# A change to a kernel

A Trainium2 kernel in raw Bass. Each change is traced through the code before it is run; then its result is given, and at the end why.

## The inputs

From the reference program:

~~~python
kernel_name = 'mk_seq_preln_d1_jaxref_r8_8492e7'
~~~

The reference program's inputs, by name, type and shape:

~~~text
L0_attn_x: float32 [2, 1024, 128]
L0_attn_h_filter: float32 [4, 128]
L0_attn_g_filter: float32 [4, 128]
L0_attn_h_synth: float32 [4, 128]
L0_attn_g_synth: float32 [4, 128]
L0_attn_norm_gamma: float32 [128]
L0_attn_norm_beta: float32 [128]
L0_ffn_gate_w: float32 [16, 128]
L0_ffn_up_w: float32 [16, 512, 128]
L0_ffn_up_b: float32 [16, 512]
L0_ffn_gw: float32 [16, 512, 128]
L0_ffn_gb: float32 [16, 512]
L0_ffn_down_w: float32 [16, 128, 512]
L0_ffn_down_b: float32 [16, 128]
L0_ffn_sh_gate_w: float32 [256, 128]
L0_ffn_sh_up_w: float32 [256, 128]
L0_ffn_sh_down_w: float32 [128, 256]
~~~

## The kernel

This version passes the check below. Parts that the changes do not touch are left out, as marked.

~~~python
from contextlib import ExitStack
import concourse.bass as bass
from concourse import mybir
ALU = mybir.AluOpType
ACT = mybir.ActivationFunctionType
AX = mybir.AxisListType
F32 = mybir.dt.float32
F16 = mybir.dt.float16
BF16 = mybir.dt.bfloat16
I32 = mybir.dt.int32
U32 = mybir.dt.uint32
U16 = mybir.dt.uint16
P = 128
LN_EPS = 1e-5
ATTN_EPS = 1e-6
HEAD = 8
def wavelet_attention_moe(nc, x, packed, weights, shared, down_b, out):
    NB, SEQ, C = x.shape
    TOK = NB * SEQ
    E, _, KINDS, FT, _ = weights.shape
    SHT = shared.shape[1] // KINDS
    CAP = -(-TOK * 2 // E)
    BLK = TOK // 256
    BPB = BLK // NB
    NT = TOK // P
    N1, N2 = SEQ // 2, SEQ // 4
    ROW = C + E
    GBUF = 7
    CH = CAP // P
    BITS = 30
    AHEAD = 13
    BETWEEN = (2, 2, 2, 2, 2, 2, 1, 1, 1, 1, 1, 1, 1, 0, 0, 0)
    LOW = 14
    HI = 16
    h_rows = nc.dram_tensor("h_rows", [TOK, ROW], F32)
    ctx = ExitStack()
    with ctx:
        ctx.enter_context(nc.allow_low_precision(reason="exact integers"))
        def sb(name, shape, dt=F32):
            return ctx.enter_context(nc.sbuf_tensor(name, shape, dt))
        def sem(name):
            return ctx.enter_context(nc.semaphore(name))
        bank = [ctx.enter_context(nc.psum_tensor(f"bank{i}", [P, 512], F32)) for i in range(8)]
        ident = sb("ident", [P, P])
        same8 = sb("same8", [P, P])
        same8_bf = sb("same8_bf", [P, P], BF16)
        earlier = sb("earlier", [P, P], BF16)
        pick = sb("pick", [P, 8])
        sel_lo = sb("sel_lo", [HI, P])
        token_no = sb("token_no", [P, 2 * P], F16)
        ident_h = sb("ident_h", [P, P], F16)
        digit = sb("digit", [P, HI, 8], F16)
        half_pow = sb("half_pow", [P, NT])
        consts = sb("consts", [P, packed.shape[1]])
# ... lines 55 to 64 left out
        sh_wT = sb("sh_wT", [P, 6, P])
# ... lines 66 to 70 left out
        x1 = sb("x1", [P, NT, C])
# ... lines 72 to 75 left out
        at = [0]
        def carve(n, base=None):
            if base is not None:
                at[0] = base
            a = area[:, at[0]:at[0] + n]
            at[0] += n
            return a
        xn_tok = carve(2048, 0).rearrange("p (i c) -> p i c", i=NT)
        xp = carve(4 * 514).rearrange("p (r b n) -> p r b n", r=2, b=NB)
        l1p = carve(2 * 516).rearrange("p (b n) -> p b n", b=NB)
        h1p = carve(2 * 514).rearrange("p (b n) -> p b n", b=NB)
        r1p = carve(2 * 514).rearrange("p (b n) -> p b n", b=NB)
        h2p = carve(2 * 258).rearrange("p (b n) -> p b n", b=NB)
        ap_ = carve(2 * 258).rearrange("p (b n) -> p b n", b=NB)
        one_hi = carve(2048, 0).bitcast(F16).rearrange("p (n a e) -> p n a e", a=HI, e=8)
        one_lo = carve(2048).bitcast(F16).rearrange("p (n b e) -> p n b e", b=HI, e=8)
        sel = carve(5 * 256).rearrange("p (k n) -> p k n", k=5)
        key = carve(3 * 128).bitcast(U16).rearrange("p (k n) -> p k n", k=3)
        bits = carve(512).bitcast(I32).rearrange("p (k n) -> p k n", k=2)
        carve(128)
        slot_i = carve(3 * 256).bitcast(I32).rearrange("p (k n) -> p k n", k=3)
        slot_h = carve(256).bitcast(F16).rearrange("p (k n) -> p k n", k=2)
        ext = carve(256)
        score2 = carve(256)
        slot_f = score2.bitcast(F16).rearrange("p (k n) -> p k n", k=2)
        xselT = carve(2 * CAP, 4104).rearrange("p (s n) -> p s n", s=2)
        hidden = carve(2 * FT * CAP).rearrange("p (s j n) -> p s j n", s=2, j=FT)
        eo = carve(2 * CH * C).rearrange("p (s c d) -> p s c d", s=2, c=CH)
        flat_hT = hT[:, :, :].rearrange("p i t -> p (i t)")
        flat_hrow = hrow[:, :, :].rearrange("p i t -> p (i t)")
# ... lines 106 to 108 left out
        vT = flat_hrow[:, 512:512 + 4 * 132].rearrange("p (k c) -> p k c", k=4)
        down_b_bc = x_tok
        junk = sb("junk", [P, 3, 256], BF16)
        sgate = sb("sgate", [P, 2, 512])
        SGB = 1024 // CAP
        sgate_e = sgate[:, :, :].rearrange("p t n -> p (t n)").rearrange("p (s n) -> p s n", n=CAP)
        UP_BANKS = [bank[i] for i in (0, 1, 2, 6, 7)]
        def up_bank(q):
            return UP_BANKS[q % len(UP_BANKS)]
        stats = sb("stats", [P, NT, 6])
        mean_var = sb("mean_var", [P, NT, 2])
        var_eps = sb("var_eps", [P, NT])
        rstd = sb("rstd", [P, NT])
        sum_var = sb("sum_var", [P, NT])
        shift = sb("shift", [P, NT])
        cnt = sb("cnt", [P, 8], BF16)
        neg_half8 = sb("neg_half8", [P, P], BF16)
        below = sb("below", [P, 256], BF16)
        search = sb("search", [P, 16])
        sh_hid = sb("sh_hid", [P, 2, 2, 512])
        sh_up = sb("sh_up", [P, 2, 512])
        sh_down = sb("sh_down", [P, 512])
        diag_c = sh_hid[:, :, :, :].rearrange("p s t n -> p (s t n)")[:, 0:10 * P].rearrange("p (k c) -> p k c", k=10)
        squares = sh_down[:, :].rearrange("p (t c) -> p t c", t=4)
        itab = sb("itab", [P, 32])
        itabT = sb("itabT", [HI, 256])
        rows = sb("rows", [P, 2, CH, 8], U32)
        s_x = [sem(f"s_x{h}") for h in range(2 * NB)]
# ... lines 137 to 203 left out
        s_shsil = sem("s_shsil")
        s_shhid = sem("s_shhid")
        s_shout = sem("s_shout")
        s_base = sem("s_base")
        s_store = sem("s_store")
        s_lasthid = sem("s_lasthid")
        s_lastbase = sem("s_lastbase")
        s_pos = sem("s_pos")
        s_posT = sem("s_posT")
        s_hot = sem("s_hot")
        s_tab = sem("s_tab")
        s_itab = sem("s_itab")
        s_itT = sem("s_itT")
        s_itTe = sem("s_itTe")
        s_spread = sem("s_spread")
        s_rows = sem("s_rows")
        s_gath = [sem(f"s_gath{i}") for i in range(GBUF)]
        s_xsT = sem("s_xsT")
        s_xs = sem("s_xs")
# ... lines 223 to 229 left out
        s_dve = sem("s_dve")
# ... lines 231 to 235 left out
        PHASE = ((1, 0), (0, 1), (1, 1), (0, 2))
        TAPS = (((0, 0), (1, 1), (2, 2)), ((3, 1), (4, 2)))
        def tap_sum(f, k):
            return (taps[:, 8 + 4 * f:9 + 4 * f], comb[:, f, 2:3], taps[:, 11 + 4 * f:12 + 4 * f],
                    comb[:, f, 0:1], comb[:, f, 1:2])[k]
        NORMS = [("x", 0), ("x", 1), ("x1", 0), ("x1", 1), ("x1", 2), ("x1", 3)]
        def norm_no(kind, g):
            return NORMS.index((kind, g)) + 1
        def norm_tiles_of(n):
            kind, g = NORMS[n - 1]
            return tiles(g) if kind == "x" else group(g)
        LAST = NT // 4 - 1
        def group(g):
            return slice(4 * g, 4 * g + 4)
        def psum_t(i):
            return bank[i // 4][:, (i % 4) * P:(i % 4 + 1) * P]
        def tiles(b):
            return slice(b * NT // NB, (b + 1) * NT // NB)
        ROUNDS = [b for b in range(BITS - LOW - 2, -1, -2)] + [b for b in range(LOW - 2, -1, -2)]
        PERIOD = 5
        EVEN_BANK = (bank[4], bank[7])
        ROUNDS_HIGH = (BITS - LOW) // 2
        def keys_of(r):
            return key[:, 0 if r < ROUNDS_HIGH else 2, :]
        block = ctx.enter_context(nc.Block())
        @block.sync
        def _(sp):
            def load_x(h):
                sp.dma_start(x_tok[:, 4 * h:4 * h + 4, :].rearrange("p (k r) c -> p k (r c)", r=2),
                             x_v[:, 2 * h:2 * h + 2, :]).then_inc(s_x[h], 16)
            load_x(0)
            load_x(1)
            sp.dma_start(consts[:, :], packed).then_inc(s_const, 16)
            load_x(2)
            load_x(3)
            sp.wait_ge(s_x[3], 16)
            sp.dma_start(sh_wT[:, :, :], shared).then_inc(s_shw, 16)
            for e in range(E):
                sp.dma_start(wT[:, e, :, :, :], weights[e]).then_inc(s_wT[e], 16)
            for b in range(NB):
                sp.wait_ge(s_hna, 1 + b)
                sp.wait_ge(s_hnv, 1 + b)
                sp.wait_ge(s_hrow, 1)
                sp.dma_start(h_v[:, b * BPB:(b + 1) * BPB, :],
                             hrow[:, tiles(b), :].rearrange("p (k r) c -> p k (r c)", r=2)).then_inc(s_hstore, 16)
            sp.dma_start(down_b_bc[:, :, :].rearrange("p e c -> p (e c)"),
                         down_b.rearrange("e c -> (e c)").partition_broadcast(P)).then_inc(s_db_in, 16)
            for n in range(NT // 4):
                if n < LAST:
                    sp.wait_ge(s_base, n + 1)
                else:
                    sp.wait_ge(s_lastbase, 1)
                sp.dma_start(out_v[:, 2 * n:2 * n + 2, :],
                             x1[:, 4 * n:4 * n + 4, :].rearrange("p (k r) c -> p k (r c)", r=2)).then_inc(s_store, 16)
            sp.wait_ge(s_hstore, 16 * NB)
            sp.wait_ge(s_store, 16 * (NT // 4))
            sp.wait_ge(s_scat, 16 * CH * E)
        @block.gpsimd
        def _(pool):
            step = [0]
            def link(ins):
                step[0] += 1
                ins.then_inc(s_pool, 1)
                pool.wait_ge(s_pool, step[0])
            link(pool.memset(ident[:, :], 0.0))
            pool.affine_select(out=ident[:, :], in_=ident[:, :], compare_op=ALU.not_equal, fill=1.0, base=0,
                               pattern=[[-1, P]], channel_multiplier=1).then_inc(s_ident, 1)
            pool.memset(half_pow[:, :], -0.5)
            pool.memset(xp[:, :, :, 0:1], 0.0)
# ... lines 305 to 312 left out
            link(pool.memset(same8[:, :], 1.0))
            link(pool.affine_select(out=same8[:, :], in_=same8[:, :], compare_op=ALU.is_ge, fill=0.0, base=0,
                                    pattern=[[-8, 16], [0, 8]], channel_multiplier=1))
            link(pool.affine_select(out=same8[:, :], in_=same8[:, :], compare_op=ALU.is_ge, fill=0.0, base=7,
                                    pattern=[[8, 16], [0, 8]], channel_multiplier=-1))
            pool.tensor_copy(ident_h[:, :], ident[:, :])
            pool.tensor_copy(same8_bf[:, :], same8[:, :])
            pool.tensor_scalar(neg_half8[:, :], same8[:, :], -0.5, 0.0, ALU.mult, ALU.add)
            pool.memset(cnt[:, 4:6], 0.0)
            pool.memset(cnt[:, 6:7], float(P))
            pool.affine_select(out=earlier[:, :], in_=same8[:, :], compare_op=ALU.is_ge, fill=0.0, base=-1,
                               pattern=[[1, P]], channel_multiplier=-1)
            link(pool.memset(sel_lo[:, :], 1.0))
            link(pool.affine_select(out=sel_lo[:, :], in_=sel_lo[:, :], compare_op=ALU.is_ge, fill=0.0, base=0,
                                    pattern=[[1, P]], channel_multiplier=-8))
            link(pool.affine_select(out=sel_lo[:, :], in_=sel_lo[:, :], compare_op=ALU.is_ge, fill=0.0, base=7,
                                    pattern=[[-1, P]], channel_multiplier=8))
            pool.iota(digit[:, :, :], pattern=[[1, HI], [0, 8]], base=0, channel_multiplier=0,
                      allow_small_or_imprecise_dtypes=True)
            pool.iota(token_no[:, :], pattern=[[1, 2], [256, BLK], [0, E]], base=0, channel_multiplier=2,
                      allow_small_or_imprecise_dtypes=True).then_inc(s_masks, 1)
            def norm_scale(n):
                w = norm_tiles_of(n)
                pool.wait_ge(s_stats, n)
                pool.tensor_tensor(rstd[:, w], var_eps[:, w], half_pow[:, w], ALU.pow).then_inc(s_rstd, 1)
            def sum_scale(g):
                pool.wait_ge(s_sq, g + 1)
                link(pool.tensor_scalar(sum_var[:, group(g)], sum_var[:, group(g)], 1.0, LN_EPS, ALU.mult, ALU.add))
                pool.tensor_tensor(sum_var[:, group(g)], sum_var[:, group(g)], half_pow[:, group(g)],
                                   ALU.pow).then_inc(s_sumrstd, 1)
            norm_scale(norm_no("x", 0))
            norm_scale(norm_no("x", 1))
            sum_scale(0)
            sum_scale(1)
            norm_scale(norm_no("x1", 0))
            sum_scale(2)
            norm_scale(norm_no("x1", 1))
            sum_scale(3)
            norm_scale(norm_no("x1", 2))
            norm_scale(norm_no("x1", 3))
            def shared_add(n):
                pool.wait_ge(s_shdn, n + 1)
                for k in range(4):
                    x1_k = x1[:, 4 * n + k, :]
                    last = pool.tensor_tensor(x1_k, sh_down[:, k * P:(k + 1) * P], x1_k, ALU.add)
                last.then_inc(s_base, 1)
            for n in range(LAST):
                for t in range(SHT):
                    pool.wait_ge(s_shsil, SHT * n + t + 1)
                    pool.wait_ge(s_shupe, SHT * n + t + 1)
                    if n >= 2:
                        pool.wait_ge(s_shout, n - 1)
                    for k in range(0, 512, P):
                        last = pool.tensor_tensor(sh_hid[:, n % 2, t, k:k + P], sh_up[:, t, k:k + P], sgate[:, t, k:k + P],
                                                  ALU.mult)
                    last.then_inc(s_shhid, 1)
                if n:
                    shared_add(n - 1)
            shared_add(LAST - 1)
            def gather(e, c):
                g, k = divmod(e, 8)
                if e % 8 == 0 and c == 0:
                    pool.wait_ge(s_rows, g + 1)
                if e >= GBUF and c == 0:
                    pool.wait_ge(s_eo, CH * (e - GBUF + 1))
                pool.indirect_dma_start(out=gath[:, e % GBUF, c, :], out_offset=None, in_=h_rows[:, :],
                                        in_offset=bass.IndirectOffsetOnAxis(ap=rows[:, g, c, k:k + 1], axis=0),
                                        ).then_inc(s_gath[e % GBUF], 16)
            def scatter(e):
                g, k = divmod(e, 8)
                if e == 0:
                    pool.wait_ge(s_store, 16 * (NT // 4))
                else:
                    pool.wait_ge(s_scat, 16 * CH * e)
                for c in range(CH):
                    pool.wait_ge(s_eo, CH * e + c + 1)
                    pool.indirect_dma_start(out=out_rows, in_=eo[:, e % 2, c, :], in_offset=None,
                                            out_offset=bass.IndirectOffsetOnAxis(ap=rows[:, g, c, k:k + 1], axis=0),
                                            compute_op=ALU.add).then_inc(s_scat, 16)
# ... lines 392 to 400 left out
        def weigh(act, e):
            act.wait_ge(s_eb, e + 1)
            for c in range(CH):
                act.activation(eo[:, e % 2, c, :], eo[:, e % 2, c, :], ACT.Copy,
                               scale=gath[:, e % GBUF, c, C + e:C + e + 1]).then_inc(s_eo, 1)
        @block.scalar
        def _(act):
            def diagonals(dst, src, scales):
                for k, scale in enumerate(scales):
                    last = act.activation(dst[:, k, :], src, ACT.Copy, scale=scale)
                last.then_inc(s_diag, 1)
            def norm_tiles(those, dst, src):
                for i in those:
                    last = act.activation(dst(i), src(i), ACT.Identity, bias=shift[:, i:i + 1],
                                          scale=rstd[:, i:i + 1])
                return last
            def norm_x(b):
                act.wait_ge(s_shift, b + 1)
                norm_tiles(range(8 * b + 1, 8 * b + 8, 2), lambda i: xn_tok[:, i, :],
                           lambda i: x_tok[:, i, :]).then_inc(s_xna, 1)
            def keep_xp(b, r):
                act.wait_ge(s_xnT, 2 * b + r + 1)
                act.copy(xp[:, r, b, 1:N1 + 1], bank[2 * b + r][:, :]).then_inc(s_xp, 1)
            act.wait_ge(s_ident, 1)
            act.wait_ge(s_const, 16)
            diagonals(diag[:, 0:4, :], ident[:, :], [taps[:, 4 + k:5 + k] for k in range(4)])
            act.wait_ge(s_gcp, 1)
            act.copy(gate_cT[:, :], bank[6][:, 0:E]).then_inc(s_gc, 1)
            norm_x(0)
            act.wait_ge(s_pad, 1)
# ... lines 431 to 438 left out
            act.wait_ge(s_h1, 1)
            act.copy(h1p[:, 0, 1:N1 + 1], bank[4][:, :]).then_inc(s_h1a, 1)
            diagonals(diag[:, 9:14, :], ident[:, :], [tap_sum(1, k) for k in range(5)])
            diagonals(diag[:, 4:9, :], ident[:, :], [tap_sum(0, k) for k in range(5)])
            act.wait_ge(s_l2, 1)
            act.activation(expf[:, :], l2f[:, :], ACT.Exp).then_inc(s_exp, 1)
            act.wait_ge(s_qvT, 1)
            act.copy(vT[:, :, 0:C], bank[6][:, :].rearrange("p (k c) -> p k c", k=4)).then_inc(s_vT, 1)
            act.wait_ge(s_qvT, 2)
            act.copy(kT[:, :], bank[7][:, :]).then_inc(s_kT, 1)
            diagonals(diag_c[:, 0:5, :], centre[:, :], [tap_sum(0, k) for k in range(5)])
            act.wait_ge(s_attnT, 2)
            act.copy(ap_[:, 1, 1:N2 + 1], bank[7][:, 0:N2]).then_inc(s_apa, 1)
            def keep_odd(b):
                act.wait_ge(s_up2, b + 1)
                act.copy(r1p[:, b, 2:N1 + 2:2], bank[5 + b][:, 0:N2]).then_inc(s_r1a, 1)
            keep_odd(0)
            def square_sum(g):
                act.wait_ge(s_up1, g + 1)
                if g:
                    act.wait_ge(s_sq, g)
                for i in range(4 * g, 4 * g + 4):
                    last = act.activation(squares[:, i % 4, :], psum_t(i), ACT.Square, scale=C ** -0.5, accum_out=sum_var[:, i:i + 1])
                last.then_inc(s_sq, 1)
            def features(those):
                act.wait_ge(s_shift, norm_no("x1", those[0] // 4))
                return norm_tiles(those, lambda i: hrow[:, i, 0:C], lambda i: x1[:, i, :])
            def keep_x1T(g):
                act.wait_ge(s_x1Tp, g + 1)
                act.copy(x1T[:, g % 2, :], bank[6 + g % 2][:, :]).then_inc(s_x1T, 1)
            def keep_hT(g):
                act.wait_ge(s_hTp, g + 1)
                act.copy(hT[:, group(g), :].rearrange("p i t -> p (i t)"), bank[6 + g % 2][:, :]).then_inc(s_hT, 1)
            square_sum(0)
            keep_odd(1)
# ... lines 474 to 486 left out
            keep_hT(0)
            def keep_down(n):
                act.wait_ge(s_shout, n + 1)
                if n:
                    act.wait_ge(s_base, n)
                act.copy(sh_down[:, :], bank[4][:, :]).then_inc(s_shdn, 1)
            def count_third(r):
                act.wait_ge(s_cand, r + 1)
                act.activation(below[:, :], keys_of(r), ACT.Sign, bias=search[:, 4:5], scale=-1.0,
                               accum_out=cnt[:, 2:3]).then_inc(s_cnta, 1)
            def keep_shared(n, part):
                t, kind = divmod(part, 2)
                if kind:
                    act.wait_ge(s_shu, SHT * n + t + 1)
                    act.copy(sh_up[:, t, :], bank[2 + t][:, :]).then_inc(s_shupe, 1)
                    return
                if n:
                    act.wait_ge(s_shhid, SHT * (n - 1) + t + 1)
                act.wait_ge(s_shg, SHT * n + t + 1)
                act.activation(sgate[:, t, :], bank[t][:, :], ACT.Silu).then_inc(s_shsil, 1)
            def keep_part(r):
                n, part = divmod(r, PERIOD)
                if part < 4:
                    keep_shared(n, part)
                elif n:
                    keep_down(n - 1)
            for r in range(len(ROUNDS)):
                count_third(r)
                if r:
# ... lines 516 to 518 left out
                if r == PERIOD:
                    features((4 * LAST, 4 * LAST + 1))
                if r == PERIOD + 1:
                    features((4 * LAST + 2,))
                if r == PERIOD + 2:
                    features((4 * LAST + 3,)).then_inc(s_hna, 1)
                if r in (8, 12):
                    keep_hT(r // 4)
            keep_part(len(ROUNDS) - 1)
            keep_down(LAST - 1)
            for part in (0, 2):
                keep_shared(LAST, part)
            for q in range(E * FT):
                e, j = divmod(q, FT)
                act.wait_ge(s_gu, q + 1)
                if q >= SGB:
                    act.wait_ge(s_hid, q - SGB + 1)
                act.activation(sgate_e[:, q % SGB, :], up_bank(q)[:, CAP:2 * CAP], ACT.Silu,
                               bias=biasT[:, 1, j, e:e + 1]).then_inc(s_sil, 1)
# ... lines 538 to 541 left out
        def _(dve):
            step = [0]
            def link(ins):
                step[0] += 1
                ins.then_inc(s_dve, 1)
                dve.wait_ge(s_dve, step[0])
            def row_stats(n, src):
                w = norm_tiles_of(n)
                for i in range(w.start, w.stop):
                    if n <= NB and i % 4 == 0:
                        dve.wait_ge(s_x[i // 4], 16)
                    last = dve.bn_stats(stats[:, i, :], src(i))
                link(last)
                for i in range(w.start, w.stop):
                    last = dve.bn_aggr(mean_var[:, i, :], stats[:, i, :])
                link(last)
                dve.tensor_scalar(var_eps[:, w], mean_var[:, w, 1], LN_EPS, None, ALU.add).then_inc(s_stats, 1)
            def norm_shift(n):
                w = norm_tiles_of(n)
                dve.wait_ge(s_rstd, n)
                dve.scalar_tensor_tensor(shift[:, w], mean_var[:, w, 0], -1.0, rstd[:, w], ALU.mult, ALU.mult).then_inc(s_shift, 1)
            def norm_tiles(those, dst, src):
                for i in those:
                    last = dve.tensor_scalar(dst(i), src(i), rstd[:, i:i + 1], shift[:, i:i + 1], ALU.mult, ALU.add)
                return last
            dve.wait_ge(s_ident, 1)
            dve.tensor_reduce(pick[:, :], ident[:, :].rearrange("p (a e) -> p e a", e=8), AX.X, ALU.add)
            dve.tensor_scalar(centre[:, :], ident[:, :], -1.0 / C, None, ALU.add).then_inc(s_centre, 1)
            tok = lambda i: x_tok[:, i, :]
            row_stats(1, tok)
# ... lines 572 to 594 left out
            def level2(dst, t0, k):
                src = l1p[:, :, k:k + N1:2]
                if k == 0:
                    return dve.tensor_scalar(dst, src, taps[:, t0:t0 + 1], None, ALU.mult)
                return dve.scalar_tensor_tensor(dst, src, taps[:, t0 + k:t0 + k + 1], dst, ALU.mult, ALU.add)
            def add_beta(g):
                dve.tensor_tensor(x_tok[:, group(g), :], x_tok[:, group(g), :],
                                  beta_bc.unsqueeze(1).to_broadcast([P, 4, C]), ALU.add)
            def high1(k):
                r, o = PHASE[k]
                dst, src = h1p[:, 1, 1:N1 + 1], xp[:, r, 1, o:o + N1]
                if k == 0:
                    return dve.tensor_scalar(dst, src, taps[:, 4:5], None, ALU.mult)
                return dve.scalar_tensor_tensor(dst, src, taps[:, 4 + k:5 + k], dst, ALU.mult, ALU.add)
# ... lines 609 to 626 left out
            dve.tensor_tensor(kvz[:, :, 0:C], kv[:, :, 0:C],
                              same8[:, :].unsqueeze(1).to_broadcast([P, NB, P]), ALU.mult).then_inc(s_kvm, 1)
            link(high1(1))
            link(high1(2))
# ... lines 631 to 635 left out
            for b in range(NB):
                dve.tensor_tensor(attn_tok[:, b, :, :].rearrange("p t (h d) -> p t h d", d=HEAD),
                                  nd[b][:, :, 0:C].rearrange("p t (h d) -> p t h d", d=HEAD),
                                  rden[:, b, :, :].unsqueeze(3).to_broadcast([P, N2 // P, C // HEAD, HEAD]),
                                  ALU.mult).then_inc(s_attn, 1)
            high1(3).then_inc(s_h1v, 1)
            dve.wait_ge(s_xna, NB)
# ... lines 643 to 657 left out
            def x1_t(i):
                return x1[:, i, :]
            def block_out(g):
                dve.wait_ge(s_sumrstd, g + 1)
                for i in range(4 * g, 4 * g + 4):
                    last = dve.scalar_tensor_tensor(x1[:, i, :], psum_t(i), sum_var[:, i:i + 1], gamma_bc, ALU.mult, ALU.mult)
                link(last)
                dve.tensor_tensor(x1[:, group(g), :], x1[:, group(g), :], x_tok[:, group(g), :], ALU.add).then_inc(s_x1b, 1)
            def stats_of_x1(g):
                dve.wait_ge(s_x1b, g + 1)
                row_stats(norm_no("x1", g), x1_t)
            add_beta(2)
            add_beta(3)
            def features(g):
                dve.wait_ge(s_shift, norm_no("x1", g))
                norm_tiles(range(4 * g, 4 * g + 4), lambda i: hrow[:, i, 0:C], x1_t).then_inc(s_hnv, 1)
            for g in range(LAST + 1):
# ... lines 675 to 681 left out
            features(2)
            dve.wait_ge(s_rstd, norm_no("x1", LAST))
            dve.wait_ge(s_logit, 1)
            dve.tensor_tensor(logits[:, :].rearrange("p (r e k) -> p r e k", r=2, e=E),
                              bank[4][:, 0:256].rearrange("p (r e k) -> p r e k", r=2, e=E),
                              rstd[:, :].rearrange("p (k r) -> p r k", r=2).unsqueeze(2).to_broadcast([P, 2, E, BLK]),
                              ALU.mult).then_inc(s_scaled, 1)
            norm_shift(norm_no("x1", LAST))
            dve.wait_ge(s_score, 1)
# ... lines 691 to 701 left out
            def raise_thr(bit):
                return dve.scalar_tensor_tensor(thr, reached, float(1 << bit), thr, ALU.mult, ALU.add)
# ... lines 704 to 740 left out
            gt, eq, scan_gt, scan_eq = (sel[:, k, :] for k in range(4))
            slot_gt, slot_eq = slot_f[:, 0, :], slot_f[:, 1, :]
            dve.tensor_scalar(gt, both, found, 0.0, ALU.is_gt, ALU.add, accum_out=cnt[:, 0:1])
            dve.tensor_scalar(eq, both, found, 0.0, ALU.is_equal, ALU.add,
                              accum_out=cnt[:, 1:2]).then_inc(s_cnt, 1)
            dve.wait_ge(s_cnt, len(ROUNDS) + 1)
            dve.tensor_tensor_scan(scan_gt, gt, gt, 0.0, ALU.add, ALU.max)
            link(dve.tensor_tensor_scan(scan_eq, eq, eq, 0.0, ALU.add, ALU.max))
            dve.wait_ge(s_tot, len(ROUNDS) + 1)
            dve.scalar_tensor_tensor(slot_gt, scan_gt, bank[5][:, 510:511], gt, ALU.add, ALU.mult)
            dve.scalar_tensor_tensor(slot_eq, scan_eq, bank[5][:, 511:512], eq, ALU.add, ALU.mult).then_inc(s_pos, 1)
            dve.wait_ge(s_posT, 1)
            link(dve.tensor_scalar(slot_i[:, 0, :].rearrange("p (r k e) -> p r k e", r=2, k=BLK),
                                   bank[5][:, 0:256].rearrange("p (r e k) -> p r k e", r=2, k=BLK),
                                   -1.0, None, ALU.add))
            dve.tensor_scalar(slot_i[:, 1, :], slot_i[:, 0, :], 4, None, ALU.arith_shift_right)
            link(dve.tensor_scalar(slot_i[:, 2, :], slot_i[:, 0, :], HI - 1, None, ALU.bitwise_and))
            link(dve.tensor_copy(slot_h[:, :, :], slot_i[:, 1:3, :]))
            def one_hot(dst, k, g):
                part = slot_h[:, k, :].rearrange("p (n e) -> p n e", e=8)[:, g::2, :]
                return dve.tensor_tensor(dst[:, g::2, :, :], part.unsqueeze(2).to_broadcast([P, NT, HI, 8]),
                                         digit[:, :, :].unsqueeze(1).to_broadcast([P, NT, HI, 8]), ALU.is_equal)
            def times_token(g):
                lo = one_lo[:, g::2, :, :]
                tok_g = token_no[:, :].rearrange("p (n e) -> p n e", e=8)[:, g::2, :]
                return dve.tensor_tensor(lo, lo, tok_g.unsqueeze(2).to_broadcast([P, NT, HI, 8]), ALU.mult)
            def own_expert(g):
                dve.wait_ge(s_tab, g + 1)
                link(dve.tensor_tensor(ext[:, 0:P].rearrange("p (b e) -> p b e", e=8),
                                       bank[6 + g][:, 0:P].rearrange("p (b e) -> p b e", e=8),
                                       pick[:, :].unsqueeze(1).to_broadcast([P, HI, 8]), ALU.mult))
                dve.tensor_reduce(itab[:, g * HI:(g + 1) * HI], ext[:, 0:P].rearrange("p (b e) -> p b e", e=8), AX.X,
                                  ALU.add).then_inc(s_itab, 1)
            def keep_table(g):
                dve.wait_ge(s_itT, g + 1)
                dve.tensor_copy(itabT[:, g * P:(g + 1) * P], bank[5][0:HI, 0:P]).then_inc(s_itTe, 1)
            def slot_rows(g):
                dve.wait_ge(s_spread, g + 1)
                link(dve.tensor_tensor(ext[:, P:2 * P].rearrange("p (g e a) -> p g e a", g=CH, e=8),
                                       bank[5][:, P:2 * P].rearrange("p (g a e) -> p g e a", g=CH, e=8),
                                       pick[:, :].unsqueeze(1).unsqueeze(1).to_broadcast([P, CH, 8, 8]), ALU.mult))
                dve.tensor_reduce(rows[:, g, :, :].rearrange("p c e -> p (c e)"),
                                  ext[:, P:2 * P].rearrange("p (m a) -> p m a", a=8), AX.X, ALU.add).then_inc(s_rows, 1)
            link(one_hot(one_lo, 1, 0))
            times_token(0)
            one_hot(one_hi, 0, 0).then_inc(s_hot, 1)
            link(one_hot(one_lo, 1, 1))
            own_expert(0)
            times_token(1)
            keep_table(0)
            one_hot(one_hi, 0, 1).then_inc(s_hot, 1)
            slot_rows(0)
            for t in range(SHT):
                dve.wait_ge(s_shsil, SHT * LAST + t + 1)
                dve.wait_ge(s_shu, SHT * LAST + t + 1)
                dve.tensor_tensor(sh_hid[:, LAST % 2, t, :], bank[2 + t][:, :], sgate[:, t, :], ALU.mult).then_inc(s_lasthid, 1)
            own_expert(1)
            keep_table(1)
            slot_rows(1)
            def keep_x(e):
                dve.wait_ge(s_xsT, e + 1)
                if e >= 2:
                    dve.wait_ge(s_gu, FT * (e - 1))
                dve.tensor_copy(xselT[:, e % 2, :], bank[5][:, 0:CAP]).then_inc(s_xs, 1)
            def add_bias(e):
                dve.wait_ge(s_dn, e + 1)
                if e >= 2:
                    dve.wait_ge(s_scat, 16 * CH * (e - 1))
                dve.tensor_tensor(eo[:, e % 2, :, :], bank[3 + e % 2][:, 0:CAP].rearrange("p (c d) -> p c d", c=CH),
                                  down_b_bc[:, e, :].unsqueeze(1).to_broadcast([P, CH, C]), ALU.add).then_inc(s_eb, 1)
            dve.wait_ge(s_shout, LAST + 1)
            last_x1 = x1[:, group(LAST), :].rearrange("p i c -> p (i c)")
            dve.wait_ge(s_base, LAST)
            dve.tensor_tensor(last_x1, bank[4][:, :], last_x1, ALU.add).then_inc(s_lastbase, 1)
            dve.wait_ge(s_db_in, 16)
            keep_x(0)
            for q in range(E * FT):
                e, j = divmod(q, FT)
                dve.wait_ge(s_sil, q + 1)
                if e >= 2:
                    dve.wait_ge(s_dn, e - 1)
                dve.scalar_tensor_tensor(hidden[:, e % 2, j, :], up_bank(q)[:, 0:CAP], biasT[:, 0, j, e:e + 1],
                                         sgate_e[:, q % SGB, :], ALU.add, ALU.mult).then_inc(s_hid, 1)
                if j == 1 and e > 0:
                    add_bias(e - 1)
# ... lines 826 to 829 left out
        def _(pe):
            pe.wait_ge(s_ident, 1)
            def stay_warm(n, spare):
                for _ in range(n):
                    pe.matmul(spare[:, 0:P], ident[:, :], ident[:, :], start=True, stop=True)
# ... lines 835 to 838 left out
            def turn_xn(b, r):
                pe.wait_ge((s_xnv, s_xna)[r], b + 1)
                for k in range(BPB):
                    last = pe.transpose(bank[2 * b + r][:, k * P:(k + 1) * P], xn_tok[:, 2 * (b * BPB + k) + r, :],
                                        ident[:, :])
                last.then_inc(s_xnT, 1)
            def analyse_high(k):
                r, o = PHASE[k]
                return pe.matmul(bank[4][:, :], diag[:, k, :], xp[:, r, 0, o:o + N1], start=(k == 0), stop=(k == 3))
# ... lines 848 to 857 left out
            def place(n, t):
                blk, par = divmod(4 * n + t, 2)
                return blk // BPB, par, (blk % BPB) * P, bank[n][:, t * P:(t + 1) * P]
            def add_xn(n):
                pe.wait_ge(s_xp, 2 * (n // 2) + 2)
                for t in range(4):
                    b, par, m0, dst = place(n, t)
                    pe.matmul(dst, xp[:, par, b, m0 + 1:m0 + 1 + P], ident[:, :], start=(t == 0), stop=False,
                              is_transpose=True, skip_group_check=True)
            def synth(n, those, band, d0):
                for t in those:
                    b, par, m0, dst = place(n, t)
                    for k, o in TAPS[par]:
                        last = pe.matmul(dst, band[:, b, m0 + o:m0 + o + P], diag_c[:, d0 - 4 + k, :], start=False,
                                         stop=(d0 == 4 and o == 2), skip_group_check=True)
                return last
            def synth2_high(n, those=range(4)):
                pe.wait_ge((s_h1a, s_h1v)[n // 2], 1)
                pe.wait_ge(s_diag, 2)
                synth(n, those, h1p, 9)
            def synth2_low(n):
                pe.wait_ge(s_diag, 5)
                pe.wait_ge(s_r1v, n // 2 + 1)
                pe.wait_ge(s_r1a, n // 2 + 1)
                synth(n, range(4), r1p, 4).then_inc(s_up1, 1)
            def synth1_even(b):
                for k, o in TAPS[0]:
                    last = pe.matmul(EVEN_BANK[b][:, 0:N2], diag[:, 9 + k, :], h2p[:, b, o:o + N2], start=(k == 0),
                                     stop=(o == 2))
                last.then_inc(s_up2h, 1)
            def synth1_odd(b, band, d0):
                for k, o in TAPS[1]:
                    last = pe.matmul(bank[5 + b][:, 0:N2], diag[:, d0 + k, :], band[:, b, o:o + N2],
                                     start=(d0 == 9 and k == 3), stop=(d0 == 4 and o == 2), skip_group_check=True)
                return last
# ... lines 893 to 941 left out
            def turn_x1(n):
                pe.wait_ge(s_x1b, n + 1)
                if n >= 2:
                    pe.wait_ge(s_x1T, n - 1)
                for t in range(4):
                    last = pe.transpose(bank[6 + n % 2][:, t * P:(t + 1) * P], x1[:, 4 * n + t, :], ident[:, :])
                last.then_inc(s_x1Tp, 1)
# ... lines 949 to 953 left out
            def features_T(n):
                pe.wait_ge(s_hna, 1)
                if n == 0:
                    pe.wait_ge(s_x1T, LAST + 1)
                if n in (1, 2):
                    pe.wait_ge(s_hnv, n)
# ... lines 960 to 966 left out
            def router(n):
                pe.wait_ge(s_x1T, n + 1)
                for t in range(4):
                    blk, par = divmod(4 * n + t, 2)
                    o = par * P + blk
                    last = pe.matmul(bank[4][:, o:par * P + P:BLK], x1T[:, n % 2, t * P:(t + 1) * P], gate_cT[:, :],
                                     start=True, stop=True)
                return last
            WARM_T = (0, 8, 8, 0)
            WARM_1 = 2
            WARM_I, WARM_E, WARM_S, WARM_L, WARM_C = 0, 0, 6, 3, 10
# ... lines 978 to 991 left out
            def count(n):
                pe.wait_ge(s_cand, n)
                pe.matmul(bank[5][:, 509:512], same8_bf[:, :], cnt[:, 4:7], start=True, stop=False, skip_group_check=True)
                pe.wait_ge(s_cnta, n)
                pe.matmul(bank[5][:, 511:512], neg_half8[:, :], cnt[:, 2:3], start=False, stop=False, skip_group_check=True)
                pe.wait_ge(s_cnt, n)
                pe.matmul(bank[5][:, 509:511], same8_bf[:, :], cnt[:, 0:2], start=False, stop=True,
                          skip_group_check=True).then_inc(s_tot, 1)
            def shared_up(n, t, kind):
                if n:
                    pe.wait_ge((s_shsil, s_shupe)[kind], SHT * (n - 1) + t + 1)
                pe.wait_ge(s_hT, n + 1)
                rhs = hT[:, 4 * n:4 * n + 4, :].rearrange("p i t -> p (i t)")
                pe.matmul(bank[2 * kind + t][:, :], sh_wT[:, 2 * kind + t, :], rhs, start=True,
                          stop=True).then_inc((s_shg, s_shu)[kind], 1)
            def shared_down(n, t):
                if n < LAST:
                    pe.wait_ge(s_shhid, SHT * (n + 1))
                else:
                    pe.wait_ge(s_lasthid, SHT)
                if n:
                    pe.wait_ge(s_shdn, n)
                for k in range(SHT):
                    last = pe.matmul(bank[4][:, t * P:(t + 1) * P], sh_hid[:, n % 2, k, t * P:(t + 1) * P], sh_wT[:, 4 + k, :],
                                     start=(k == 0), stop=(k == SHT - 1))
                if t == 3:
                    last.then_inc(s_shout, 1)
            stay_warm(WARM_C, bank[7])
            pe.wait_ge(s_shw, 16)
            pe.wait_ge(s_score, 1)
            for r in range(len(ROUNDS)):
                count(r + 1)
                n, part = divmod(r, PERIOD)
                if n < LAST and part < 4:
                    shared_up(n, part // 2, part % 2)
                    if n:
# ... lines 1028 to 1030 left out
                if r in (1, 7, 11):
                    features_T(1 + r // 4)
            pe.wait_ge(s_cnt, len(ROUNDS) + 1)
            pe.matmul(bank[5][:, 510:511], earlier[:, :], cnt[:, 0:1], start=True, stop=True)
            pe.matmul(bank[5][:, 511:512], same8_bf[:, :], cnt[:, 0:1], start=True, stop=False)
            pe.matmul(bank[5][:, 511:512], earlier[:, :], cnt[:, 1:2], start=False, stop=True).then_inc(s_tot, 1)
            for t in range(4):
                shared_down(LAST - 1, t)
            pe.wait_ge(s_pos, 1)
            for r in range(2):
                for k in range(2):
                    last = pe.matmul(bank[5][:, r * P:(r + 1) * P], slot_f[:, k, r:256:2], ident_h[:, :], start=(k == 0),
                                     stop=(k == 1))
            last.then_inc(s_posT, 1)
            for t in range(4):
                shared_up(LAST, t // 2, t % 2)
            stay_warm(WARM_I, bank[6])
            def table(g):
                pe.wait_ge(s_hot, g + 1)
                for i in range(NT):
                    n = 2 * i + g
                    last = pe.matmul(bank[6 + g][:, 0:P], one_hi[:, n, :, :].rearrange("p a e -> p (a e)"),
                                     one_lo[:, n, :, :].rearrange("p b e -> p (b e)"), start=(i == 0), stop=(i == NT - 1))
                last.then_inc(s_tab, 1)
            def turn_table(g):
                pe.wait_ge(s_itab, g + 1)
                pe.transpose(bank[5][0:HI, 0:P], itab[:, g * HI:(g + 1) * HI], ident[:, :]).then_inc(s_itT, 1)
            def spread(g):
                pe.wait_ge(s_itTe, g + 1)
                pe.matmul(bank[5][:, P:2 * P], sel_lo[:, :], itabT[:, g * P:(g + 1) * P], start=True,
                          stop=True).then_inc(s_spread, 1)
# ... lines 1062 to 1064 left out
            table(1)
            pe.wait_ge(s_shsil, SHT * (LAST + 1))
            stay_warm(WARM_1, bank[1])
            pe.wait_ge(s_rows, 1)
            turn_table(1)
            spread(1)
            def turn_x(e):
                pe.wait_ge(s_gath[e % GBUF], 16 * CH * (e // GBUF + 1))
                if e == 0:
                    pe.wait_ge(s_rows, 2)
                else:
                    pe.wait_ge(s_xs, e)
                for c in range(CH):
                    last = pe.transpose(bank[5][:, c * P:(c + 1) * P], gath[:, e % GBUF, c, 0:C], ident[:, :])
                last.then_inc(s_xsT, 1)
            LAG = 2
            def down(q):
                e, j = divmod(q, FT)
                pe.wait_ge(s_hid, q + 1)
                if q == FT:
                    pe.wait_ge(s_lastbase, 1)
                if j == 0 and e >= 2:
                    pe.wait_ge(s_eb, e - 1)
                for c in range(CH):
                    last = pe.matmul(bank[3 + e % 2][:, c * P:(c + 1) * P], hidden[:, e % 2, j, c * P:(c + 1) * P],
                                     wT[:, e, 2, j, :], start=(j == 0 and c == 0), stop=(j == FT - 1),
                                     skip_group_check=True)
                if j == FT - 1:
                    last.then_inc(s_dn, 1)
            for t in range(4):
                shared_down(LAST, t)
            turn_x(0)
            for q in range(E * FT):
                e, j = divmod(q, FT)
                if j == 0:
                    pe.wait_ge(s_wT[e], 16)
                    pe.wait_ge(s_xs, e + 1)
                if q >= len(UP_BANKS):
                    pe.wait_ge(s_hid, q - len(UP_BANKS) + 1)
                pe.matmul(up_bank(q)[:, 0:CAP], wT[:, e, 0, j, :], xselT[:, e % 2, :], start=True, stop=True)
                pe.matmul(up_bank(q)[:, CAP:2 * CAP], wT[:, e, 1, j, :], xselT[:, e % 2, :], start=True,
                          stop=True).then_inc(s_gu, 1)
                if q >= LAG:
                    down(q - LAG)
                if j == 2 and e + 1 < E:
                    turn_x(e + 1)
            for q in range(E * FT - LAG, E * FT):
                down(q)
_OUTS = [((2, 1024, 128), 'float32')]
def _laid_out(inputs):
# ... lines 1115 to 1118 left out
    E, F, D = ffn("up_w").shape
# ... lines 1120 to 1132 left out
def kernel(**inputs):
# ... lines 1134 to 1139 left out
    for name, a in _laid_out(inputs).items():
        arrays[f"in_{name}_dram"] = a
        args.append(nc.dram_tensor(f"in_{name}_dram", a.shape, _mybir.dt.from_np(a.dtype), kind="ExternalInput").ap())
    for i, (shape, dtype) in enumerate(_OUTS):
        dt = _mybir.dt.from_np(_np.dtype(dtype))
        args.append(nc.dram_tensor(f"out_{i}_dram", shape, dt, kind="ExternalOutput").ap())
# ... lines 1146 to 1149 left out
~~~

## The check

Each version is built for the chip and then run in the instruction-level simulator with its race detector on. The run must end, and the outputs must be finite and agree with the reference within bounds. A version can fail by a data race, a semaphore race, a deadlock, NaN or inf, wrong values, a read of memory that it has not written, or a refusal by the build. The simulator fills memory that was never written with NaN and refuses most reads of bytes that still belong to an earlier tile.

## Change 1, to the kernel above

~~~diff
--- before.py
+++ after.py
@@ -32,6 +32,7 @@
     BETWEEN = (2, 2, 2, 2, 2, 2, 1, 1, 1, 1, 1, 1, 1, 0, 0, 0)
     LOW = 14
     HI = 16
+    ROUND16 = 1.5 * 2 ** 27
     h_rows = nc.dram_tensor("h_rows", [TOK, ROW], F32)
     ctx = ExitStack()
     with ctx:
@@ -93,7 +94,9 @@
         key = carve(3 * 128).bitcast(U16).rearrange("p (k n) -> p k n", k=3)
         bits = carve(512).bitcast(I32).rearrange("p (k n) -> p k n", k=2)
         carve(128)
-        slot_i = carve(3 * 256).bitcast(I32).rearrange("p (k n) -> p k n", k=3)
+        slot_y = carve(256)
+        slot_s = carve(256)
+        carve(256)
         slot_h = carve(256).bitcast(F16).rearrange("p (k n) -> p k n", k=2)
         ext = carve(256)
         score2 = carve(256)
@@ -115,6 +118,9 @@
         UP_BANKS = [bank[i] for i in (0, 1, 2, 6, 7)]
         def up_bank(q):
             return UP_BANKS[q % len(UP_BANKS)]
+        slots = bank[5][:, 0:256].rearrange("p (r e k) -> p r k e", r=2, k=BLK)
+        def by_token(v):
+            return v[:, :].rearrange("p (r k e) -> p r k e", r=2, k=BLK)
         stats = sb("stats", [P, NT, 6])
         mean_var = sb("mean_var", [P, NT, 2])
         var_eps = sb("var_eps", [P, NT])
@@ -210,6 +216,7 @@
         s_lastbase = sem("s_lastbase")
         s_pos = sem("s_pos")
         s_posT = sem("s_posT")
+        s_slots = sem("s_slots")
         s_hot = sem("s_hot")
         s_tab = sem("s_tab")
         s_itab = sem("s_itab")
@@ -281,10 +288,10 @@
             sp.dma_start(down_b_bc[:, :, :].rearrange("p e c -> p (e c)"),
                          down_b.rearrange("e c -> (e c)").partition_broadcast(P)).then_inc(s_db_in, 16)
             for n in range(NT // 4):
-                if n < LAST:
+                if n < LAST - 1:
                     sp.wait_ge(s_base, n + 1)
                 else:
-                    sp.wait_ge(s_lastbase, 1)
+                    sp.wait_ge(s_lastbase, n - LAST + 2)
                 sp.dma_start(out_v[:, 2 * n:2 * n + 2, :],
                              x1[:, 4 * n:4 * n + 4, :].rearrange("p (k r) c -> p k (r c)", r=2)).then_inc(s_store, 16)
             sp.wait_ge(s_hstore, 16 * NB)
@@ -327,7 +334,7 @@
                                     pattern=[[1, P]], channel_multiplier=-8))
             link(pool.affine_select(out=sel_lo[:, :], in_=sel_lo[:, :], compare_op=ALU.is_ge, fill=0.0, base=7,
                                     pattern=[[-1, P]], channel_multiplier=8))
-            pool.iota(digit[:, :, :], pattern=[[1, HI], [0, 8]], base=0, channel_multiplier=0,
+            pool.iota(digit[:, :, :], pattern=[[-1, HI], [0, 8]], base=-1, channel_multiplier=0,
                       allow_small_or_imprecise_dtypes=True)
             pool.iota(token_no[:, :], pattern=[[1, 2], [256, BLK], [0, E]], base=0, channel_multiplier=2,
                       allow_small_or_imprecise_dtypes=True).then_inc(s_masks, 1)
@@ -368,7 +375,8 @@
                     last.then_inc(s_shhid, 1)
                 if n:
                     shared_add(n - 1)
-            shared_add(LAST - 1)
+            pool.wait_ge(s_itTe, 1)
+            pool.memset(cnt[:, 7:8], 0.0)
             def gather(e, c):
                 g, k = divmod(e, 8)
                 if e % 8 == 0 and c == 0:
@@ -525,7 +533,8 @@
                 if r in (8, 12):
                     keep_hT(r // 4)
             keep_part(len(ROUNDS) - 1)
-            keep_down(LAST - 1)
+            act.wait_ge(s_posT, 1)
+            act.copy(by_token(slot_s), slots).then_inc(s_slots, 1)
             for part in (0, 2):
                 keep_shared(LAST, part)
             for q in range(E * FT):
@@ -750,12 +759,10 @@
             dve.scalar_tensor_tensor(slot_gt, scan_gt, bank[5][:, 510:511], gt, ALU.add, ALU.mult)
             dve.scalar_tensor_tensor(slot_eq, scan_eq, bank[5][:, 511:512], eq, ALU.add, ALU.mult).then_inc(s_pos, 1)
             dve.wait_ge(s_posT, 1)
-            link(dve.tensor_scalar(slot_i[:, 0, :].rearrange("p (r k e) -> p r k e", r=2, k=BLK),
-                                   bank[5][:, 0:256].rearrange("p (r e k) -> p r k e", r=2, k=BLK),
-                                   -1.0, None, ALU.add))
-            dve.tensor_scalar(slot_i[:, 1, :], slot_i[:, 0, :], 4, None, ALU.arith_shift_right)
-            link(dve.tensor_scalar(slot_i[:, 2, :], slot_i[:, 0, :], HI - 1, None, ALU.bitwise_and))
-            link(dve.tensor_copy(slot_h[:, :, :], slot_i[:, 1:3, :]))
+            link(dve.tensor_scalar(by_token(slot_y), slots, -(HI + 1) / 2, ROUND16, ALU.add, ALU.add))
+            dve.wait_ge(s_slots, 1)
+            link(dve.scalar_tensor_tensor(slot_h[:, 1, :], slot_y[:, :], ROUND16, slot_s[:, :], ALU.subtract,
+                                          ALU.subtract))
             def one_hot(dst, k, g):
                 part = slot_h[:, k, :].rearrange("p (n e) -> p n e", e=8)[:, g::2, :]
                 return dve.tensor_tensor(dst[:, g::2, :, :], part.unsqueeze(2).to_broadcast([P, NT, HI, 8]),
@@ -781,15 +788,21 @@
                                        pick[:, :].unsqueeze(1).unsqueeze(1).to_broadcast([P, CH, 8, 8]), ALU.mult))
                 dve.tensor_reduce(rows[:, g, :, :].rearrange("p c e -> p (c e)"),
                                   ext[:, P:2 * P].rearrange("p (m a) -> p m a", a=8), AX.X, ALU.add).then_inc(s_rows, 1)
+            def add_shared(n, src):
+                x1_n = x1[:, group(n), :].rearrange("p i c -> p (i c)")
+                dve.wait_ge(s_shout, n + 1)
+                dve.tensor_tensor(x1_n, src[:, :], x1_n, ALU.add).then_inc(s_lastbase, 1)
+            dve.tensor_scalar(slot_h[:, 0, :], slot_y[:, :], HI - ROUND16, -1.0 / HI, ALU.add, ALU.mult)
             link(one_hot(one_lo, 1, 0))
             times_token(0)
             one_hot(one_hi, 0, 0).then_inc(s_hot, 1)
             link(one_hot(one_lo, 1, 1))
             own_expert(0)
+            keep_table(0)
+            slot_rows(0)
             times_token(1)
-            keep_table(0)
             one_hot(one_hi, 0, 1).then_inc(s_hot, 1)
-            slot_rows(0)
+            add_shared(LAST - 1, bank[4])
             for t in range(SHT):
                 dve.wait_ge(s_shsil, SHT * LAST + t + 1)
                 dve.wait_ge(s_shu, SHT * LAST + t + 1)
@@ -808,10 +821,7 @@
                     dve.wait_ge(s_scat, 16 * CH * (e - 1))
                 dve.tensor_tensor(eo[:, e % 2, :, :], bank[3 + e % 2][:, 0:CAP].rearrange("p (c d) -> p c d", c=CH),
                                   down_b_bc[:, e, :].unsqueeze(1).to_broadcast([P, CH, C]), ALU.add).then_inc(s_eb, 1)
-            dve.wait_ge(s_shout, LAST + 1)
-            last_x1 = x1[:, group(LAST), :].rearrange("p i c -> p (i c)")
-            dve.wait_ge(s_base, LAST)
-            dve.tensor_tensor(last_x1, bank[4][:, :], last_x1, ALU.add).then_inc(s_lastbase, 1)
+            add_shared(LAST, bank[7])
             dve.wait_ge(s_db_in, 16)
             keep_x(0)
             for q in range(E * FT):
@@ -1009,10 +1019,10 @@
                     pe.wait_ge(s_shhid, SHT * (n + 1))
                 else:
                     pe.wait_ge(s_lasthid, SHT)
-                if n:
+                if 0 < n < LAST:
                     pe.wait_ge(s_shdn, n)
                 for k in range(SHT):
-                    last = pe.matmul(bank[4][:, t * P:(t + 1) * P], sh_hid[:, n % 2, k, t * P:(t + 1) * P], sh_wT[:, 4 + k, :],
+                    last = pe.matmul(bank[7 if n == LAST else 4][:, t * P:(t + 1) * P], sh_hid[:, n % 2, k, t * P:(t + 1) * P], sh_wT[:, 4 + k, :],
                                      start=(k == 0), stop=(k == SHT - 1))
                 if t == 3:
                     last.then_inc(s_shout, 1)
@@ -1081,8 +1091,6 @@
             def down(q):
                 e, j = divmod(q, FT)
                 pe.wait_ge(s_hid, q + 1)
-                if q == FT:
-                    pe.wait_ge(s_lastbase, 1)
                 if j == 0 and e >= 2:
                     pe.wait_ge(s_eb, e - 1)
                 for c in range(CH):
@@ -1099,6 +1107,8 @@
                 if j == 0:
                     pe.wait_ge(s_wT[e], 16)
                     pe.wait_ge(s_xs, e + 1)
+                if q == len(UP_BANKS) - 1:
+                    pe.wait_ge(s_lastbase, 2)
                 if q >= len(UP_BANKS):
                     pe.wait_ge(s_hid, q - len(UP_BANKS) + 1)
                 pe.matmul(up_bank(q)[:, 0:CAP], wT[:, e, 0, j, :], xselT[:, e % 2, :], start=True, stop=True)
~~~

### Trace

1. Hunks in order.
- `ROUND16 = 1.5 * 2 ** 27`: a new constant.
- `slot_i` (768 words) becomes `slot_y`, `slot_s` and a 256-word gap; later offsets are unchanged.
- `slots` is a view of `bank[5][:, 0:256]`; `by_token` is a view helper.
- New semaphore `s_slots`.
- Sync: stores n=2 and n=3 wait for `s_lastbase` 1 and 2.
- Pool: `digit` becomes -1, -2, ..., -16.
- Pool: `shared_add(LAST - 1)` is removed; a wait on `s_itTe` and a memset of `cnt[:, 7:8]` are added.
- ScalarE: `keep_down(LAST - 1)` is removed; a copy from `slots` to `slot_s` after `s_posT` is added, incrementing `s_slots`.
- VectorE: the integer digit split is replaced by fp32 rounding; it reads `slots` and `slot_s`, and writes `slot_y` and `slot_h`.
- VectorE: `add_shared` is new; `keep_table(0)` and `slot_rows(0)` move earlier; `add_shared(LAST - 1, bank[4])` is added.
- VectorE: the last add reads `bank[7]`.
- TensorE: `shared_down(LAST)` writes `bank[7]` and drops its `s_shdn` wait.
- TensorE: the `s_lastbase` wait leaves `down` and becomes `s_lastbase >= 2` at q=4.

2. Constants. x has shape 2×1024×128, so TOK=2048, NT=16, LAST=3, BLK=8. `token_no` holds 256 columns = 2·8·E, so E=16 and CAP=256, CH=2. SHT = 6/3 = 2 from `sh_wT`, taking KINDS=3.

3. Who touches `bank[5][:, 0:256]` after the change? TensorE writes it in the slot matmuls and ends with `last.then_inc(s_posT, 1)`. Two readers now follow:
- ScalarE: `act.wait_ge(s_posT, 1)`, then `act.copy(by_token(slot_s), slots).then_inc(s_slots, 1)`.
- VectorE: `dve.wait_ge(s_posT, 1)`, then `link(dve.tensor_scalar(by_token(slot_y), slots, -(HI + 1) / 2, ROUND16, ALU.add, ALU.add))`.
Both cover all 128 partitions of bank 5, so all four quadrants.

4. Does any line order these two reads? VectorE's `dve.wait_ge(s_slots, 1)` stands after the `tensor_scalar` that reads `slots`, not before it. It guards the following read of `slot_s`, not the read of `slots` before it. ScalarE has no wait on `s_dve`. Its earlier waits, in `keep_part(14)` and `count_third(14)`, concern `s_shout`, `s_base` and `s_cand`, all raised before VectorE reaches `s_posT`. ROUNDS has 8 + 7 = 15 entries, so `keep_part(14)` is n=2, part=4, that is `keep_down(1)`. ScalarE finishes that and parks on `s_posT`. VectorE, after `s_pos`, parks on the same semaphore. One increment releases both engines into the same bank.

5. Is a read against a read a fault? The Trainium skill, page "PSUM — Partial Sum Buffer", states that two different engines on one bank and quadrant at once raise a collision error, ScalarE read with VectorE read included, and that colliding readers mostly get wrong data. It asks for a semaphore guard per bank and quadrant. The pair of step 4 has no guard, and this holds on every schedule. It is a PSUM bank conflict.

6. Arithmetic of the split. At 1.5·2^27 the fp32 spacing is 16, so `slot_y - ROUND16` is s − 8.5 rounded to a multiple of 16, where s is slot+1.
- s=0: −8.5 rounds to −16. Low: −16 − 0 = −16. High: (−16+16)·(−1/16) = 0, which matches no digit, so the token is dropped as before.
- s=1: −7.5 rounds to 0. Low −1, high −1: digits index 0 and 0.
- s=16: 7.5 rounds to 0. Low −16 (index 15), high −1.
- s=17: 8.5 rounds to 16. Low −1, high −2.
- s=256: 247.5 rounds to 240. Low −16, high −16.
`HI - ROUND16` is a multiple of 16 and exact. The values agree with the new `digit`.

7. Same-engine neighbours. `slot_y` is written under `link` before its two reads. `slot_h[:, 1, :]` is linked before `one_hot(one_lo, 1, 0)`. `slot_h[:, 0, :]` is written without an increment, but the next instruction is `link(one_hot(one_lo, 1, 0))`, whose completion wait precedes `one_hot(one_hi, 0, 0)`; the VectorE queue is in order. `times_token(1)` still follows `link(one_hot(one_lo, 1, 1))`.

8. Bytes of `slot_s`. Offsets: one_hi 0–2047, one_lo 2048–4095, sel 4096–5375, key to 5759, bits to 6271, gap to 6399, `slot_y` 6400–6655, `slot_s` 6656–6911. ScalarE writes it after `s_posT`, which follows all early users of `area`. The later aliases `hidden` and `eo` are first written by VectorE, after its own read. The write precedes the read through `s_slots`.

9. Later writes to bank 5. `turn_table(0)` waits `s_itab`, raised by VectorE after its `s_slots` wait, so ScalarE's read has finished by then.

10. Moved `keep_table(0)` and `slot_rows(0)`. They wait `s_itT >= 1` and `s_spread >= 1` before the second `s_hot`. The TensorE lines before `table(1)` (1062–1064) are left out; the printed `table(1)`, which needs `s_hot >= 2`, comes after them, and no printed line shows a cycle.

11. `add_shared(2, bank[4])`. It waits `s_shout >= 3`, raised by `shared_down(2, 3)`. The removed `keep_down(2)` and `shared_add(2)` take with them `s_shdn` = 3 and `s_base` = 3. Remaining waits: TensorE and Pool need `s_shdn` 1 and 2, sync needs `s_base` 1 and 2, ScalarE's `keep_down(1)` needs `s_base` 1, all reachable. The next writer of bank 4 is `down(q)` for e=1, behind `s_lastbase >= 2` at q=4, since with `LAG = 2` it is issued at q=FT+2 ≥ 4. Group 2 of `x1` was read by VectorE's own `features(2)` earlier.

12. `bank[7]` for `shared_down(3)`. Its earlier content is `table(1)`, read by `own_expert(1)`. TensorE passes `turn_table(1)` only after `s_itab >= 2`, which follows that read, and `shared_down(LAST, t)` comes later. `add_shared(3, bank[7])` waits `s_shout >= 4`. `up_bank(4)` is `bank[7]` and waits `s_lastbase >= 2`. VectorE reaches that add before `keep_x(0)`, so the wait at q=4 is met.

13. The dropped `dve.wait_ge(s_base, LAST)`. Group 3 of `x1` is read by ScalarE's `features` with `s_hna`; TensorE's `features_T` waits `s_hna`, and `s_shout` is raised later on that queue, which orders the read before the add.

14. `s_lastbase` is raised twice by one engine in program order, so the sync waits 1 and 2 match groups 2 and 3. The pool memset of `cnt[:, 7:8]` touches a column that no printed matmul reads (`cnt[:, 4:7]` stops at 6), and `s_itTe >= 1` is reached.

15. Weighing. The unguarded ScalarE and VectorE reads of bank 5, both released by `s_posT`, are present on every schedule and come first in time among the changed lines. The arithmetic, the semaphore counts and the bank 4 and bank 7 reuse close on printed lines. A deadlock through the unseen TensorE lines is only possible and would come later. The forecast is a failure by PSUM bank conflict on bank 5.

Verdict before the run: it fails with a data race (chance of passing: 17 in 100).

### Result

The version failed with a data race.

~~~text
PsumBankConflict: PSUM bank conflict (core 0): Activation READ(bank5) and the earlier DVE READ(bank5) both use PSUM bank 5, partitions 0-31, and nothing orders them: the earlier instruction is DVE instruction #272 and engine Activation is only synchronized with DVE instructions through #271.
Prior Instruction I-1339 : DVE TensorScalarPtr wait:S[s_posT]>=1 out=[dt.float32@area_set+6400:[[8224, 128], [1, 256]]] in=[dt.float32@bank5_set:[[512, 128], [128, 2], [1, 8], [8, 16]], -8.5, 201326592] op0=AluOpType.add reverse0=False op1=AluOpType.add reverse1=False apply_transpose=False is_tensor_scalar_addr=False is_scalar_tensor_tensor=False is_tensor_tensor_scan=False negate_second_output=False  update:S[s_dve]++1
Current Instruction I-649 : ACT TensorCopy wait:S[s_posT]>=1 out=[dt.float32@area_set+6656:[[8224, 128], [1, 256]]] in=[dt.float32@bank5_set:[[512, 128], [128, 2], [1, 8], [8, 16]]]  update:S[s_slots]++1
~~~

## Trying a fix

Steps 3 to 5 found this: ScalarE's copy (I-649) and VectorE's `tensor_scalar` (I-1339, DVE #272) both read bank 5 after `s_posT>=1`; Activation knows DVE only through #271. While both read bank 5, one read must wait for the other. `s_slots` already marks ScalarE's completion, so moving its wait up suffices.

~~~diff
--- before.py
+++ after.py
@@ -760,6 +760,6 @@
             dve.scalar_tensor_tensor(slot_eq, scan_eq, bank[5][:, 511:512], eq, ALU.add, ALU.mult).then_inc(s_pos, 1)
             dve.wait_ge(s_posT, 1)
+            dve.wait_ge(s_slots, 1)
             link(dve.tensor_scalar(by_token(slot_y), slots, -(HI + 1) / 2, ROUND16, ALU.add, ALU.add))
-            dve.wait_ge(s_slots, 1)
             link(dve.scalar_tensor_tensor(slot_h[:, 1, :], slot_y[:, :], ROUND16, slot_s[:, :], ALU.subtract,
                                           ALU.subtract))
~~~

VectorE now reads `slots` only after ScalarE's copy has completed, and `slot_s` stays guarded by the same wait. ScalarE's copy needs only `s_posT` and its own earlier work, so no cycle arises, and no count changes. The remaining risk is a second fault that the first one hid: the unseen TensorE lines before `table(1)`, or the new use of bank 7. The printed waits close both as far as they show, so a pass is likely. Chance of passing: 88 in 100.

The patched version passed the check.

The pass confirms that the two reads of `slots` are ordered in the simulator; the patched version was not run on a chip. The patch cures the fault and gives up the overlap of the two reads. A ScalarE wait on VectorE's read would mend it too. That no other fault was left could not be read from the printed code alone, since the TensorE lines before `table(1)` are left out.

## Why change 1 failed

The deciding rule is in the Trainium skill, "PSUM — Partial Sum Buffer": two different engines on one bank and 32-partition quadrant at once collide, read against read included. Before the change VectorE alone read these slots after `s_posT`, so nothing had to order a second reader. A chip would be harmed when the reads overlap: the same page reports a collision error and mostly wrong data for colliding readers.

The trace in hindsight. Steps 3 to 5 decided it, and what they conclude holds. The clause of step 4 that `s_base` is raised before VectorE reaches `s_posT` is not shown: no printed line orders that Pool increment before VectorE's wait. The missing order between the two reads does not depend on it. The remark in step 15 that the two reads "come first in time among the changed lines" is too wide, since the changed `digit` iota runs early in the Pool stream. Step 2 took KINDS=3 as a guess, and steps 10 and 13 rested on partly left-out TensorE and `features_T` lines. The reason in step 13 falls short: the printed wait of `features_T` is for `s_hna >= 1`, while sync also waits for `s_hna >= 2`, so the printed wait need not cover the read of group 3. Its conclusion holds by another path: ScalarE reads group 3 before its later `count_third` calls, and TensorE waits for their `s_cnta` before it raises `s_shout` to 4. The patched version differs only in the place of the `s_slots` wait, so in the simulator its pass settles the doubts over a deadlock from the moved `keep_table(0)` and `slot_rows(0)`, the rounding split, and the reuse of banks 4 and 7.

To carry over. When a change makes a second engine read or write a PSUM bank, check that a wait orders the two accesses themselves, whichever semaphores release them, or that they use different banks or quadrants; a wait placed after one of the reads does not order that read against the other, though it can still order later accesses to the bank, as in step 9.
